# A change to a kernel

A Trainium2 kernel in raw Bass. Each change is traced through the code before it is run; then its result is given, and at the end why.

## The inputs

The reference program's inputs, by name, type and shape:

~~~text
L0_attn_x: float32 [16, 256, 128]
L0_attn_W_qkv: float32 [384, 128]
L0_attn_W_out: float32 [128, 128]
L0_ffn_centroids: float32 [16, 128]
L0_ffn_expert_biases: float32 [16]
L0_ffn_Wr: float32 [16, 128, 128]
L0_ffn_br: float32 [16, 128]
L0_ffn_Ws: float32 [2, 128, 128]
L0_ffn_bs: float32 [2, 128]
L1_attn_ln_gamma: float32 [128]
L1_attn_ln_beta: float32 [128]
L1_attn_w_qkv: float32 [128, 3072]
L1_attn_w_out: float32 [1024, 128]
L1_ffn_w1_w: float32 [512, 128]
L1_ffn_w1_s: float32 [512]
L1_ffn_w2_w: float32 [512, 128]
L1_ffn_w2_s: float32 [512]
L1_ffn_h1_w: float32 [512, 512]
L1_ffn_h1_s: float32 [512]
L1_ffn_h2_w: float32 [512, 512]
L1_ffn_h2_s: float32 [512]
L1_ffn_w3_w: float32 [128, 512]
L1_ffn_w3_s: float32 [128]
~~~

## The kernel

This version passes the check below. Parts that the changes do not touch are left out, as marked.

~~~python
import concourse.bass as bass
from concourse import mybir
# ... lines 3 to 8 stand in the diff
    AX = mybir.AxisListType
    P = 128
    SEQS, LEN, E = x.shape
    T = LEN // P
    EPS = 1e-5
    LA_GROUPS, LA_PER_GROUP, LA_D = 4, 4, 8
    LA_HEADS = LA_GROUPS * LA_PER_GROUP
    EXPERTS, PER_BANK = 16, 4
    UNITS_B = T * EXPERTS // PER_BANK
    HEADS, D = 16, 64
    PAIRS = HEADS // 2
    INNER = HEADS * D
    BLK = 512
    BLOCKS = 3 * INNER // BLK
    HID_T = 512 // P
    LAYERS = 4
    CHUNKS = 4
    CHUNK = SEQS * T // CHUNKS
    LA, MOE, SA, FFN = range(LAYERS)
    ctx = ExitStack()
    with ctx:
        def sb(name, shape, dt=F32):
            return ctx.enter_context(nc.sbuf_tensor(name, shape, dt))
        def sem(name):
# ... lines 33 to 39 stand in the diff
        ve = sb("ve", [P, T])
        rstd = sb("rstd", [P, T])
        nhalf = sb("nhalf", [P, CHUNK])
        yn = sb("yn", [P, T, E])
        xa = sb("xa", [P, T, E])
        xn = sb("xn", [P, T, E])
# ... lines 46 to 49 left out
        sm = sb("sm", [P, LA_HEADS, LA_D + 1])
        iota = sb("iota", [P, EXPERTS])
        half = sb("half", [2, P])
        rope = sb("rope", [P, T, 2, 2, D])
        la_qkv = sb("la_qkv", [P, 3 * E])
# ... lines 55 to 61 stand in the diff
        bs = sb("bs", [2, E])
        gb = sb("gb", [P, 2])
        w_qkv = sb("w_qkv", [P, 3 * INNER])
        w_out = sb("w_out", [P, PAIRS, E])
        w1T = sb("w1T", [P, HID_T * P])
        w2T = sb("w2T", [P, HID_T * P])
        h1T = sb("h1T", [P, HID_T, HID_T * P])
        h2T = sb("h2T", [P, HID_T, HID_T * P])
        w3T = sb("w3T", [P, HID_T, E])
        fs = sb("fs", [P, 4, HID_T])
# ... lines 72 to 92 stand in the diff
        NT = Y[:, 256:256 + LEN]
        s_x = [sem(f"s_x{c}") for c in range(CHUNKS)]
        s_ident, s_const = sem("s_ident"), sem("s_const")
# ... lines 96 to 102 stand in the diff
        n_rstd = [sem(f"n_rstd{r}") for r in range(5)]
        n_yn = [sem(f"n_yn{r}") for r in range(5)]
        n_x = [sem(f"n_x{r}") for r in range(5)]
        n_xn = [sem(f"n_xn{r}") for r in range(5)]
        n_u = [sem(f"n_u{r}") for r in range(5)]
        n_tp = [sem(f"n_tp{r}") for r in range(5)]
        n_xnT = [sem(f"n_xnT{r}") for r in range(5)]
        v_chain = [sem(f"v_chain{r}") for r in range(5)]
        p_chain = [sem(f"p_chain{r}") for r in range(5)]
        def reached(count):
            return max(count, 0) if isinstance(count, int) else count
# ... lines 114 to 120 left out
        def i_is(i, *ns):
            return isinstance(i, int) and i in ns
        class Chain:
# ... lines 124 to 134 left out
            def end(self):
                assert self.k == self.n, (self.k, self.n)
# ... lines 137 to 149 left out
        def seq_cols(buf, i):
            return buf[:, bass.ds(i * LEN, LEN)] if not isinstance(i, int) else buf[:, i * LEN:(i + 1) * LEN]
        POST = [0, 1, 1, 1, 1]
        PRE = [1, 1, 2, 1, 0]
        ROUNDS = [a + b for a, b in zip(POST, PRE)]
        def norm_vector(dve, r, ch, y_of, y_count=1):
# ... lines 156 to 162 left out
            def post_stats(i, p):
                dve.wait_ge(y_ready[r - 1], (i + 1) * y_count)
# ... lines 165 to 182 left out
            def pre_apply(k):
                final = k == PRE[r] - 1
                def piece(i, p):
# ... lines 186 to 190 left out
                    for t in range(T):
                        src = tile_of(X, i, t).rearrange("p a e -> p (a e)") if k == 0 else xa[:, t, :]
                        ins = nc.vector.tensor_scalar((xn if final else xa)[:, t, :], src, mv[:, t, 0:1],
                                                      rstd[:, t:t + 1], ALU.subtract, ALU.mult)
# ... lines 195 to 199 left out
            pieces = [post_stats, post_apply] if POST[r] else []
            for k in range(PRE[r]):
                pieces += [pre_stats(k), pre_apply(k)]
            return pieces
        def norm_marks(r):
            return T * ROUNDS[r] + (T if PRE[r] == 2 else 0)
        def norm_pool(pool, r, i, k):
# ... lines 207 to 214 left out
            if k == ROUNDS[r] - 1 and r == 1:
                pool.wait_ge(n_xn[r], i + 1)
                nc.gpsimd.tensor_copy(seq_tiles(U, i), xn[:, :, :]).then_inc(n_u[r], 1)
# ... lines 218 to 223 left out
        def norm_scalar(act, r, i, NT=NT):
            act.wait_ge(n_tp[r], i + 1)
            if r == 2:
                ins = nc.scalar.activation(seq_cols(XnT, i), NT, ACT.Identity, bias=gb[:, 1:2], scale=gb[:, 0:1])
            else:
                ins = nc.scalar.activation(seq_cols(XnT, i), NT, ACT.Copy)
            ins.then_inc(n_xnT[r], 1)
        def layer_begins(eng, l):
            eng.wait_ge(n_xnT[l], SEQS)
# ... lines 233 to 242 stand in the diff
        qk = carve(2, BLK)
# ... lines 244 to 250 stand in the diff
        den = carve(T * LA_HEADS)
        rden = carve(T * LA_HEADS)
        o = carve(T, E)
# ... lines 254 to 256 left out
        STB = TB[:, 256:256 + LA_HEADS * VA]
        SC = bank[4:8]
        N = NB[:, 0:T * LA_HEADS * VA]
        NH = N.rearrange("p (h c) -> p h c", c=VA)
        a_neg, a_exp, a_feat, a_qb, a_kb, a_va = (
            sem(n) for n in ("a_neg", "a_exp", "a_feat", "a_qb", "a_kb", "a_va"))
        a_s, a_m = sem("a_s"), sem("a_m")
        a_kt, a_ktok, a_sg, a_state = (sem(n) for n in ("a_kt", "a_ktok", "a_sg", "a_state"))
        a_nd, a_den, a_rden, a_o, a_ot, a_oT = (
            sem(n) for n in ("a_nd", "a_den", "a_rden", "a_o", "a_ot", "a_oT"))
        G4 = LA_GROUPS
        UNITS_A = 2 * LA_GROUPS
        def la_qk_tensor(pe, i, p):
            pe.wait_ge(x_ready[LA], i + 1)
            pe.wait_ge(a_feat, reached(i))
            nc.tensor.matmul(QKB[:, 0:LEN], la_qkv[:, 0:E], xT[:, p, :], start=True, stop=True)
            nc.tensor.matmul(QKB[:, LEN:2 * LEN], la_qkv[:, E:2 * E], xT[:, p, :], start=True, stop=True)\
                .then_inc(a_qk, 1)
        def la_v_tensor(pe, i, p):
            pe.wait_ge(x_ready[LA], i + 1)
            pe.wait_ge(a_state, reached(i))
            for t in range(T):
                ins = nc.tensor.matmul(TB[:, t * E:(t + 1) * E], xT[:, p, t * P:(t + 1) * P],
                                       la_qkv[:, 2 * E:3 * E], start=True, stop=True)
            ins.then_inc(a_v, 1)
        def la_feat_vector(dve, i, p, part):
            if part == 0:
# ... lines 284 to 295 left out
        def la_v_scalar(act, i, p):
            act.wait_ge(a_v, i + 1)
# ... lines 298 to 319 left out
        def la_mask_vector(dve, i, g, t):
# ... lines 321 to 324 left out
            nc.vector.tensor_tensor(at[:, u % 4, :, :], SC[u % 4][:, :].rearrange("p (j l) -> p j l", j=LA_PER_GROUP),
                                    tri4, ALU.mult).then_inc(a_m, 1)
# ... lines 327 to 331 left out
        def la_ktok_scalar(act, i):
            act.wait_ge(a_kt, i + 1)
            act.wait_ge(a_sg, reached(i))
            nc.scalar.activation(ktok, KTB, ACT.Copy).then_inc(a_ktok, 1)
        def la_state_tensor(pe, i, p):
            pe.wait_ge(a_ktok, i + 1)
            nc.tensor.matmul(STB, ktok, va[:, p, 0, :], start=True, stop=True).then_inc(a_sg, 1)
# ... lines 339 to 378 left out
        def la_turn_scalar(act, i):
            act.wait_ge(a_ot, i + 1)
            act.wait_ge(y_ready[LA], reached(i))
            nc.scalar.activation(oT, TB[:, 0:LEN], ACT.Copy).then_inc(a_oT, 1)
        def la_out_tensor(pe, i):
# ... lines 384 to 387 left out
            ins.then_inc(y_ready[LA], 1)
# ... lines 389 to 394 left out
        z_chain, z_stats, z_ve, z_rstd, z_xn, z_tp, z_xnT = (
            sem(n) for n in ("z_chain", "z_stats", "z_ve", "z_rstd", "z_xn", "z_tp", "z_xnT"))
# ... lines 397 to 406 left out
        def first_apply_vector(dve, c):
# ... lines 408 to 410 left out
            for k in range(CHUNK):
                ins = nc.vector.tensor_scalar(zxn[:, c % 2, k, :], X[:, c * CHUNK + k, :],
                                              zmv[:, c % 2, k, 0:1], zrstd[:, c % 2, k:k + 1],
                                              ALU.subtract, ALU.mult)
# ... lines 415 to 431 left out
        def first_turn_scalar(act, c):
            act.wait_ge(z_tp, c + 1)
            for k in range(2):
                ins = nc.scalar.activation(XnT[:, (2 * c + k) * BLK:(2 * c + k + 1) * BLK],
# ... lines 436 to 442 stand in the diff
        nm = carve(T)
        ez = carve(T, EXPERTS)
# ... lines 445 to 448 left out
        oh = carve(2, T, EXPERTS)
        gates = carve(2, T, EXPERTS)
        gT = carve(2, LEN)[0:EXPERTS, :, :]
        acc = carve(2, T, E)
        tmp = carve(T, PER_BANK, E)
        tsum = carve(T, E)
        ix8 = sb("ix8", [P, T, 8], U32)
        RB, SHB = bank[1], bank[0]
        XB0, XB = bank[2:4], bank[4:8]
        def unit_bank(p, b, t):
            return XB[(p * (UNITS_B - T) + (b - 1) * T + t) % 4] if b else XB0[t]
        b_z, b_nm, b_e, b_g, b_gt, b_gs, b_sh, b_acc = (
            sem(n) for n in ("b_z", "b_nm", "b_e", "b_g", "b_gt", "b_gs", "b_sh", "b_acc"))
        y_ready[MOE] = b_acc
        b_x = sem("b_x")
        b_tmp, b_pair, b_tsum = sem("b_tmp"), sem("b_pair"), sem("b_tsum")
        ACCS = 1 + EXPERTS - PER_BANK + 1
        def added(i, e, t):
            return (i * ACCS + 1 + e - PER_BANK) * T + t + 1
        def moe_router_tensor(pe, i, p):
            pe.wait_ge(x_ready[MOE], i + 1)
            pe.wait_ge(b_gs, reached(i))
            for t in range(T):
                ins = nc.tensor.matmul(RB[:, t * EXPERTS:(t + 1) * EXPERTS], xT[:, p, t * P:(t + 1) * P],
                                       centT[:, :], start=True, stop=True)
            ins.then_inc(b_z, 1)
        def moe_gates_tensor(pe, i, p):
            pe.wait_ge(b_g, i + 1)
            for t in range(T):
                ins = nc.tensor.transpose(RB[0:EXPERTS, 256 + t * P:256 + (t + 1) * P], gates[:, p, t, :],
# ... lines 479 to 481 left out
        def moe_router_vector(dve, ch, i, p, part):
            if part == 0:
                dve.wait_ge(b_z, i + 1)
                bias = ebias[:, :].rearrange("p (o e) -> p o e", o=1).to_broadcast([P, T, EXPERTS])
                dve.wait_ge(b_e, reached(i))
                ch.mark(nc.vector.tensor_tensor(zr, RB[:, 0:T * EXPERTS].rearrange("p (t e) -> p t e", t=T),
# ... lines 488 to 492 left out
                nc.vector.tensor_scalar(nm, t8[:, :, 0], -1.0, None, ALU.mult).then_inc(b_nm, 1)
                for t in range(T):
                    ch.mark(nc.vector.max_index(ix8[:, t, :], t8[:, t, :], zr[:, t, :]))
                ch.need()
                ch.mark(nc.vector.tensor_copy(ixf, ix8[:, :, 0:2]))
# ... lines 498 to 520 left out
        def moe_gates_scalar(act, i, p):
            act.wait_ge(b_gt, i + 1)
            act.wait_ge(b_sh, reached(i - 1))
            nc.scalar.activation(gT[:, p, :], RB[0:EXPERTS, 256:256 + LEN], ACT.Copy).then_inc(b_gs, 1)
# ... lines 525 to 534 left out
        def moe_unit_tensor(pe, i, p, u):
# ... lines 536 to 541 left out
            ins = nc.tensor.matmul(unit_bank(p, b, t)[:, :], xT[:, p, t * P:(t + 1) * P],
                                   WrT[:, b * BLK:(b + 1) * BLK], start=True, stop=True)
            ins.then_inc(b_x, 1)
        def moe_start_vector(dve, i, p):
            dve.wait_ge(b_sh, i + 1)
            for t in range(T):
                nc.vector.tensor_tensor(acc[:, p, t, :], SHB[:, t * E:(t + 1) * E],
                                        tile_of(U, i, t).rearrange("p a e -> p (a e)"), ALU.add)\
                    .then_inc(b_acc, 1)
        def moe_units_vector(dve, i, p, b, half_):
            if half_ == 0:
                for t in range(T):
                    dve.wait_ge(b_x, i * UNITS_B + b * T + t + 1)
            for k in range(half_ * PER_BANK // 2, (half_ + 1) * PER_BANK // 2):
                e = b * PER_BANK + k
                for t in range(T):
                    dve.wait_ge(b_acc, reached(added(i, e - 1, t)))
                    ins = nc.vector.scalar_tensor_tensor(
                        acc[:, p, t, :], unit_bank(p, b, t)[:, k * E:(k + 1) * E], gates[:, p, t, e:e + 1],
                        acc[:, p, t, :], ALU.mult, ALU.add)
                    ins.then_inc(b_acc, 1)
        def moe_block_scalar(act, i, p):
            for t in range(T):
                act.wait_ge(b_x, i * UNITS_B + t + 1)
                if t == 0:
                    act.wait_ge(b_tsum, reached(i))
                for e in range(PER_BANK):
                    ins = nc.scalar.activation(tmp[:, t, e, :], XB0[t][:, e * E:(e + 1) * E], ACT.Copy,
# ... lines 570 to 578 left out
        def moe_end_vector(dve, i, p):
            dve.wait_ge(b_tsum, i + 1)
            dve.wait_ge(b_acc, (i + 1) * T * ACCS - T)
# ... lines 582 to 588 stand in the diff
        pr = carve(2, T, LEN)
        pn = carve(2, T, LEN)
        pT = carve(2, T, LEN)
        oTs = carve(2, PAIRS, LEN)
        rc = carve(2, BLK)
        rs_ = carve(2, BLK)
        rq = carve(2, BLK)
        nmax = carve(HEADS, T)
        psum_ = carve(HEADS, T)
        prec = carve(HEADS, T)
# ... lines 599 to 604 stand in the diff
        c_mul = sem("c_mul")
        c_rope = sem("c_rope")
        slots = [[] for _ in range(HEADS)]
        for t in range(T):
            for b in range(BLOCKS):
                slots[t * BLOCKS + b].append(("rope" if b < 4 else "v", t, b))
                if b < 4:
                    slots[t * BLOCKS + b + 3].append(("turn", t, b))
        order = [u for s in slots for u in s]
        JUNITS = len(order)
        place = {u: k for k, u in enumerate(order)}
        ROPES, TURNS = 4 * T, JUNITS - 4 * T
# ... lines 617 to 622 stand in the diff
            bank_ = JB[k % 2]
            if order[(k - 2) % JUNITS][0] == "rope":
                pe.wait_ge(c_jv, reached(i * ROPES + jcount(k - 1, ("rope",))))
            else:
                pe.wait_ge(c_js, reached(i * TURNS + jcount(k - 1, ("v", "turn"))))
            if kind == "turn":
                pe.wait_ge(c_rope, i * ROPES + 4 * t + b + 1)
                for q in range(4):
                    ins = nc.tensor.transpose(bank_[:, q * P:(q + 1) * P], rq[:, b % 2, q * P:(q + 1) * P],
# ... lines 632 to 640 stand in the diff
            if kind != "rope":
                return
            k = place[unit]
            ru = 4 * t + b
            dve.wait_ge(c_junit, i * JUNITS + k + 1)
            dve.wait_ge(c_rope, reached(i * ROPES + ru - 1))
            src = JB[k % 2][:, :].rearrange("p (h s d) -> p h s d", s=2, d=D // 2)
            def table(m):
                return rope[:, t, b // 2, m, :].rearrange("p (o s d) -> p o s d", o=1, s=2)\
                    .to_broadcast([P, BLK // D, 2, D // 2])
            dst = [a[:, b % 2, :].rearrange("p (h s d) -> p h s d", s=2, d=D // 2) for a in (rc, rs_)]
            nc.vector.tensor_tensor(dst[0], src, table(0), ALU.mult)
            nc.vector.tensor_tensor(dst[1], src[:, :, ::-1, :], table(1), ALU.mult).then_inc(c_jv, 1)
        def sa_unit_pool(pool, i, p, unit):
# ... lines 655 to 659 left out
            before = ("turn", t, b - 2) if b >= 2 else ("turn", (t - 1) % T, b + 2)
            back = 0 if b >= 2 or t > 0 else 1
            pool.wait_ge(c_junit, reached((i - back) * JUNITS + place[before] + 1))
            nc.gpsimd.tensor_tensor(rq[:, b % 2, :], rc[:, b % 2, :], rs_[:, b % 2, :], ALU.add)\
                .then_inc(c_rope, 1)
        def sa_unit_scalar(act, i, p, unit):
# ... lines 666 to 668 left out
            k = place[unit]
            act.wait_ge(c_junit, i * JUNITS + k + 1)
            bank_ = JB[k % 2]
            if kind == "v":
                dst = V[:, p, t, (b - 4) * BLK:(b - 3) * BLK]
                src = bank_[:, :]
            else:
                dst = (QT if b < 2 else KT)[:, p, 4 * (b % 2):4 * (b % 2) + 4, t * P:(t + 1) * P]
                src = bank_[:, :].rearrange("p (q l) -> p q l", q=4)
            nc.scalar.activation(dst, src, ACT.Copy).then_inc(c_js, 1)
        def sa_scores_tensor(pe, i, p, h):
            n = i * HEADS + h
# ... lines 681 to 703 left out
        def sa_norm_vector(dve, i, h):
# ... lines 705 to 709 left out
            for t in range(T):
                ins = nc.vector.tensor_scalar(pn[:, h % 2, t, :], pr[:, h % 2, t, :], prec[:, h, t:t + 1], None,
                                              ALU.mult)
            ins.then_inc(c_pn, 1)
        def sa_turn_tensor(pe, i, h):
            n = i * HEADS + h
# ... lines 716 to 722 left out
        def sa_turn_scalar(act, i, h):
            n = i * HEADS + h
            act.wait_ge(c_t, n + 1)
            act.wait_ge(c_v, reached(n - 1))
            nc.scalar.activation(pT[:, h % 2, :, :], PB[h % 2][:, :].rearrange("p (t q) -> p t q", t=T), ACT.Copy)\
                .then_inc(c_pte, 1)
        def sa_pv_tensor(pe, i, p, h):
            n = i * HEADS + h
            pe.wait_ge(c_pte, n + 1)
            if h % 2 == 0:
                pe.wait_ge(c_oe, reached(i * PAIRS + h // 2))
            rows = slice(D * (h % 2), D * (h % 2) + D)
# ... lines 735 to 738 left out
        def sa_pv_scalar(act, i, p, h):
            act.wait_ge(c_v, i * HEADS + h + 1)
            act.wait_ge(y_ready[SA], reached(i - 1))
            nc.scalar.activation(oTs[:, p, h // 2, :], OB[:, 0:LEN], ACT.Copy).then_inc(c_oe, 1)
        def sa_out_tensor(pe, i, p):
            pe.wait_ge(c_oe, (i + 1) * PAIRS)
            pe.wait_ge(n_xnT[3], reached(i))
            for t in range(T):
                for q in range(PAIRS):
                    ins = nc.tensor.matmul(Yt[:, t, :], oTs[:, p, q, t * P:(t + 1) * P], w_out[:, q, :],
                                           start=(q == 0), stop=(q == PAIRS - 1))
            ins.then_inc(y_ready[SA], 1)
        NORM_LAG, TURN_LAG, PV_LAG = 1, 2, 3
# ... lines 752 to 767 stand in the diff
        GB, UB = (bank[1], bank[3]), (bank[2], bank[4])
# ... lines 769 to 783 stand in the diff
                act.wait_ge(d_g, 2 * i + m + 1)
                act.wait_ge(d_gg, reached(2 * (i - 1) + m + 1))
                for k in range(2):
                    ob = 2 * m + k
# ... lines 788 to 794 stand in the diff
                nc.vector.scalar_tensor_tensor(gg[:, m, :, :].rearrange("p k l -> p (k l)"),
                                               tg[:, m, :, :].rearrange("p k l -> p (k l)"), 1.0, GB[m][:, :],
# ... lines 797 to 819 stand in the diff
            xv = x.rearrange("b (t p) e -> p (b t) e", p=P)
            ov = out.rearrange("b (t p) e -> p (b t) e", p=P)
            for c in range(CHUNKS):
                part = slice(c * CHUNK, (c + 1) * CHUNK)
                sp.dma_start(X[:, part, :], xv[:, part, :]).then_inc(s_x[c], 16)
# ... lines 825 to 829 left out
            sp.dma_start(la_qkv[:, :], w["L0_attn_W_qkv"]).then_inc(s_w[LA], 16)
            sp.dma_start(la_out[:, :], w["L0_attn_W_out"]).then_inc(s_w[LA], 16)
            for dst, src in ((centT[:, :], w["L0_ffn_centroids"]), (WrT[:, :], w["L0_ffn_Wr"]),
                             (br[:, :], w["L0_ffn_br"]), (WsT[:, :, :], w["L0_ffn_Ws"]), (bs[:, :], w["L0_ffn_bs"]),
                             (ebias[:, :], w["L0_ffn_expert_biases"].to_broadcast([P, EXPERTS]))):
                sp.dma_start(dst, src).then_inc(s_w[MOE], 16)
            for dst, src in ((gb[:, 0:1], w["L1_attn_ln_gamma"]), (gb[:, 1:2], w["L1_attn_ln_beta"]),
                             (w_qkv[:, :], w["L1_attn_w_qkv"]),
                             (w_out[:, :, :], w["L1_attn_w_out"].rearrange("(q p) e -> p q e", p=P))):
                sp.dma_start(dst, src).then_inc(s_w[SA], 16)
            for dst, src in ((w1T[:, :], w["L1_ffn_w1_w"]), (w2T[:, :], w["L1_ffn_w2_w"]),
                             (h1T[:, :, :], w["L1_ffn_h1_w"].rearrange("(k p) o -> p k o", p=P)),
                             (h2T[:, :, :], w["L1_ffn_h2_w"].rearrange("(k p) o -> p k o", p=P)),
                             (w3T[:, :, :], w["L1_ffn_w3_w"].rearrange("(k p) o -> p k o", p=P)),
                             (fs[:, :, :], w["L1_ffn_scales"]),
                             (s3[:, :], w["L1_ffn_w3_s"].to_broadcast([P, E]))):
                sp.dma_start(dst, src).then_inc(s_w[FFN], 16)
# ... lines 847 to 851 left out
        def _(pool):
# ... lines 853 to 857 left out
            pool_xT(pool, LA, 0, 0)
            pool_xT(pool, LA, 1, 1)
            def la_step(i, p):
                if not i_is(i, 0, 1):
                    norm_pool(pool, 1, i - LA_LAG, 0)
                if i_is(i, 0):
# ... lines 864 to 869 stand in the diff
            for i in range(SEQS - LA_LAG, SEQS):
                for k in range(ROUNDS[1]):
                    norm_pool(pool, 1, i, k)
            layer_begins(pool, MOE)
            pool_xT(pool, MOE, 0, 0)
            pool_xT(pool, MOE, 1, 1)
            def moe_step(i, p):
                moe_block_pool(pool, i)
                for k in range(ROUNDS[2]):
                    if k == ROUNDS[2] - 1 and not i_is(i, SEQS - 2, SEQS - 1):
                        pool_xT(pool, MOE, i + 2, p)
                    if not i_is(i, 0):
                        norm_pool(pool, 2, i - 1, k)
            over_sequences(pool, moe_step)
# ... lines 884 to 896 stand in the diff
                            sa_unit_pool(pool, i + 1, 1 - p, u)
                    if h in SA_ROUND_SLOTS and not (i_is(i, 0)):
                        norm_pool(pool, 3, i - 1, SA_ROUND_SLOTS.index(h))
            over_sequences(pool, sa_step)
# ... lines 901 to 910 stand in the diff
            norm_pool(pool, 4, SEQS - 1, 0)
        @block.vector
        def _(dve):
            chains = [Chain(dve, v_chain[r], n) for r, n in enumerate(
                (norm_marks(0), norm_marks(1), norm_marks(2), norm_marks(3), norm_marks(4)))]
            def run_piece(r, pieces, k, i, p):
                ch = chains[r]
                if k == 0:
                    ch.begin(i)
# ... lines 920 to 926 stand in the diff
                    first_stats_vector(dve, c + 1)
                first_apply_vector(dve, c)
            dve.wait_ge(s_const, 16 * 7)
            for part in range(2):
                la_feat_vector(dve, 0, 0, part)
            n1 = norm_vector(dve, 1, chains[1], lambda p: Yt)
            def la_step(i, p):
                more, live = not i_is(i, SEQS - 1, SEQS), not i_is(i, SEQS)
                for g in range(LA_GROUPS):
# ... lines 936 to 941 left out
                    if g == 1 and more:
                        la_feat_vector(dve, i + 1, 1 - p, 0)
                    if not i_is(i, 0, 1):
                        run_piece(1, n1, g, i - LA_LAG, p)
                    if live:
                        la_mask_vector(dve, i, g, 1)
                    if g == 2 and more:
# ... lines 949 to 951 left out
            for k in range(len(n1)):
                run_piece(1, n1, k, SEQS - 1, 1)
            layer_begins(dve, MOE)
            dve.wait_ge(s_w[MOE], 16 * 6)
            nc.vector.tensor_tensor(Wsh[:, :], WsT[:, 0, :], WsT[:, 1, :], ALU.add).then_inc(s_wsh, 1)
            dve.wait_ge(s_wsh, 1)
            nc.vector.tensor_scalar(Wsh[:, :], Wsh[:, :], 0.5, None, ALU.mult).then_inc(s_wsh, 1)
            rch = Chain(dve, b_rch, MOE_ROUTER_MARKS)
            rch.begin(0)
            for part in range(2):
                moe_router_vector(dve, rch, 0, 0, part)
            rch.end()
            n2 = norm_vector(dve, 2, chains[2], lambda p: acc[:, p, :, :], T * ACCS)
            def moe_step(i, p):
                moe_start_vector(dve, i, p)
                for slot, works in enumerate(MOE_SLOTS):
                    moe_units_vector(dve, i, p, 1 + slot // 2, slot % 2)
                    for what, part in works:
                        if what == "norm" and not i_is(i, 0):
                            run_piece(2, n2, part, i - 1, 1 - p)
                        if what == "router" and not i_is(i, SEQS - 1):
                            if part == 0:
                                rch.begin(i + 1)
                            moe_router_vector(dve, rch, i + 1, 1 - p, part)
                moe_end_vector(dve, i, p)
            over_sequences(dve, moe_step)
# ... lines 978 to 985 stand in the diff
                if at:
                    sa_norm_vector(dve, at[0], at[2])
                if not i_is(i, SEQS):
                    sa_max_vector(dve, i, h)
            def sa_step(i, p):
                for h in range(HEADS):
                    sa_slot(i, p, h)
# ... lines 993 to 998 stand in the diff
            for h in range(SA_DRAIN):
                sa_slot(SEQS, 0, h)
            for k in range(len(n3)):
                run_piece(3, n3, k, SEQS - 1, 1)
            layer_begins(dve, FFN)
            dve.wait_ge(s_w[FFN], 16 * 7)
            nc.vector.tensor_scalar(s1h[:, :], fs[:, 0, :], 0.5, None, ALU.mult).then_inc(s_fs, 1)
# ... lines 1006 to 1025 stand in the diff
        def _(act):
            for c in range(CHUNKS):
                first_turn_scalar(act, c)
            act.wait_ge(s_va, 1)
# ... lines 1030 to 1033 left out
            def la_step(i, p):
                more = not i_is(i, SEQS - 1, SEQS)
                if more:
# ... lines 1037 to 1040 left out
                if more:
# ... lines 1042 to 1044 left out
                if more:
# ... lines 1046 to 1049 left out
            layer_begins(act, MOE)
            act.wait_ge(s_w[SA], 16 * 4)
# ... lines 1052 to 1065 left out
            layer_begins(act, SA)
            for u in order:
# ... lines 1068 to 1080 left out
            def sa_step(i, p):
                for h in range(HEADS):
# ... lines 1083 to 1085 left out
            over_sequences(act, sa_step)
            for h in range(SA_DRAIN):
                sa_slot(SEQS, 0, h)
# ... lines 1089 to 1095 stand in the diff
                    for k in range(2):
                        ob = 2 * m + k
                        ins = nc.scalar.activation(dst[:, ob, :], HB[m][:, k * LEN:(k + 1) * LEN], ACT.Gelu,
# ... lines 1099 to 1105 stand in the diff
                act.wait_ge(d_y, reached(i))
                gelu(i, 1, f2, d_m2, d_a2)
            over_sequences(act, ffn_step)
        @block.tensor
        def _(pe):
# ... lines 1111 to 1114 left out
            pe.wait_ge(s_w[LA], 32)
# ... lines 1116 to 1118 left out
            def la_step(i, p):
                more, live = not i_is(i, SEQS - 1, SEQS), not i_is(i, SEQS)
                for g in range(LA_GROUPS):
# ... lines 1122 to 1132 left out
                    if g == 0 and more:
                        la_qk_tensor(pe, i + 1, 1 - p)
                    if g == 1 and more:
# ... lines 1136 to 1138 left out
                if more:
# ... lines 1140 to 1146 left out
            layer_begins(pe, MOE)
            pe.wait_ge(s_w[MOE], 16 * 6)
# ... lines 1149 to 1157 left out
            def moe_step(i, p):
                more = not i_is(i, SEQS - 1)
                if more:
# ... lines 1161 to 1165 left out
                if more:
# ... lines 1167 to 1171 left out
            over_sequences(pe, moe_step, 4)
            norm_tensor(pe, 2, SEQS - 2)
# ... lines 1174 to 1179 stand in the diff
                if not i_is(i, SEQS):
                    sa_scores_tensor(pe, i, p, h)
# ... lines 1182 to 1192 left out
            def sa_step(i, p):
                for h in range(HEADS):
# ... lines 1195 to 1198 left out
            for h in range(SA_DRAIN):
                sa_slot(SEQS, 0, h)
# ... lines 1201 to 1222 stand in the diff
    "L0_ffn_centroids": lambda a: a.T,
    "L0_ffn_expert_biases": lambda a: a[None, :],
    "L0_ffn_Wr": lambda a: a.transpose(2, 0, 1).reshape(a.shape[2], -1),
# ... lines 1226 to 1239 left out
def _constants(np):
# ... lines 1241 to 1250 left out
    c["half"] = np.full((2, 128), 0.5, f)
# ... lines 1252 to 1260 left out
def kernel(**inputs):
# ... lines 1262 to 1276 left out
    shape = inputs["L0_attn_x"].shape
# ... lines 1278 to 1281 left out
~~~

## The check

Each version is built for the chip and then run in the instruction-level simulator with its race detector on. The run must end, and the outputs must be finite and agree with the reference within bounds. A version can fail by a data race, a semaphore race, a deadlock, NaN or inf, wrong values, a read of memory that it has not written, or a refusal by the build. The simulator fills memory that was never written with NaN and refuses most reads of bytes that still belong to an earlier tile. The race detector takes semaphore waits and drains, with what follows from them, as order. Queue order serves between TensorE's matmuls and transposes, except in the row-tile case below; on another engine it does not order a compute instruction's write after an earlier compute instruction's read, whatever the distance. It also counts as data races, when nothing orders them, two engines on one PSUM bank and 32-partition quadrant, reads included; two matmuls from different row tiles of one tiling mode into one bank and quadrant; and two Pool instructions in which different Q7 cores both read or both write the same 16 partitions, the cores being counted from each operand's start partition. A wait on an engine's compute instruction covers its earlier compute instructions. Most reads of SBUF or PSUM bytes last written under another tensor's name are refused, padding included.

## Change 1, to the kernel above

~~~diff
--- before.py
+++ after.py
@@ -3,6 +3,7 @@
 from contextlib import ExitStack
 def block_kernel(nc, x, w, const, out):
     F32 = mybir.dt.float32
+    F32R = mybir.dt.float32r
     U32 = mybir.dt.uint32
     ALU = mybir.AluOpType
     ACT = mybir.ActivationFunctionType
@@ -33,7 +34,6 @@
             return ctx.enter_context(nc.semaphore(name))
         X = sb("X", [P, SEQS * T, E])
         XnT = sb("XnT", [P, SEQS * LEN])
-        U = sb("U", [P, SEQS * T, E])
         xT = sb("xT", [P, 2, LEN])
         stat = sb("stat", [P, T, 6])
         mv = sb("mv", [P, T, 2])
@@ -55,7 +55,6 @@
         la_out = sb("la_out", [P, E])
         centT = sb("centT", [P, EXPERTS])
         ebias = sb("ebias", [P, EXPERTS])
-        WrT = sb("WrT", [P, EXPERTS * E])
         br = sb("br", [EXPERTS, E])
         WsT = sb("WsT", [P, 2, E])
         Wsh = sb("Wsh", [P, E])
@@ -72,21 +71,48 @@
         s1h = sb("s1h", [P, HID_T])
         s12 = sb("s12", [P, HID_T])
         s3 = sb("s3", [P, E])
-        WORK = 2 * (2 * PAIRS * LEN + T * INNER) + 3 * 2 * LEN * 2 + 2 * PAIRS * LEN + 6 * BLK + 8 * HEADS
-        work = sb("work", [P, WORK])
-        top = [0]
-        def carve(*shape):
-            n = 1
-            for s in shape:
-                n *= s
-            a = work[:, top[0]:top[0] + n]
-            top[0] += n
-            assert top[0] <= WORK
-            names = "abcde"[:len(shape)]
-            if len(shape) > 1:
-                a = a.rearrange(f"p ({' '.join(names)}) -> p {' '.join(names)}",
-                                **{c: s for c, s in zip(names, shape)})
-            return a
+        first_set, second_set, third_set = ExitStack(), ExitStack(), ExitStack()
+        def carver(work, size):
+            top = [0]
+            def carve(*shape):
+                n = 1
+                for s in shape:
+                    n *= s
+                a = work[:, top[0]:top[0] + n]
+                top[0] += n
+                assert top[0] <= size
+                names = "abcde"[:len(shape)]
+                if len(shape) > 1:
+                    a = a.rearrange(f"p ({' '.join(names)}) -> p {' '.join(names)}",
+                                    **{c: s for c, s in zip(names, shape)})
+                return a
+            return carve
+        FIRST = 11900
+        U = first_set.enter_context(nc.sbuf_tensor("U", [P, SEQS * T, E], F32))
+        WrT = first_set.enter_context(nc.sbuf_tensor("WrT", [P, EXPERTS * E], F32))
+        work = first_set.enter_context(nc.sbuf_tensor("work", [P, FIRST], F32))
+        first_set.close()
+        SECOND = 2 * (2 * PAIRS * LEN + T * INNER) + 3 * 2 * LEN * 2 + 2 * PAIRS * LEN + 6 * BLK + 8 * HEADS
+        assert SECOND >= SEQS * T * E + EXPERTS * E + FIRST
+        work2 = second_set.enter_context(nc.sbuf_tensor("work2", [P, SECOND], F32))
+        w_hi = second_set.enter_context(nc.sbuf_tensor("w_hi", [P, 3 * INNER], F32R))
+        w_lo = second_set.enter_context(nc.sbuf_tensor("w_lo", [P, 3 * INNER], F32R))
+        sx_hi = second_set.enter_context(nc.sbuf_tensor("sx_hi", [P, LEN], F32R))
+        sx_lo = second_set.enter_context(nc.sbuf_tensor("sx_lo", [P, LEN], F32R))
+        second_set.close()
+        THIRD = 2 * 2 * 2 * LEN + 3 * HID_T * LEN + 2 * T * E
+        work3 = third_set.enter_context(nc.sbuf_tensor("work3", [P, THIRD], F32))
+        def pair(name, *shape):
+            return [third_set.enter_context(nc.sbuf_tensor(f"{name}_{part}", [P, *shape], F32R))
+                    for part in ("hi", "lo")]
+        w1S, w2S = pair("w1", HID_T * P), pair("w2", HID_T * P)
+        h1S, h2S = pair("h1", HID_T, HID_T * P), pair("h2", HID_T, HID_T * P)
+        xS, hS, f1S = pair("fx", LEN), pair("fh", HID_T, LEN), pair("ff", HID_T, LEN)
+        third_set.close()
+        def split_product(out, a, b, start, stop):
+            for k, (x_, y_) in enumerate(((a[1], b[0]), (a[0], b[1]), (a[0], b[0]))):
+                ins = nc.tensor.matmul(out, x_, y_, start=start and k == 0, stop=stop and k == 2)
+            return ins
         bank = [ctx.enter_context(nc.psum_tensor(f"bank{b}", [P, BLK], F32)) for b in range(8)]
         Y = bank[0]
         Yt = Y[:, 0:T * E].rearrange("p (t e) -> p t e", t=T)
@@ -96,7 +122,7 @@
         s_w = [sem(f"s_w{l}") for l in range(LAYERS)]
         s_out = sem("s_out")
         s_nhalf, s_va, s_wsh, s_fs, b_rch = (sem(n) for n in ("s_nhalf", "s_va", "s_wsh", "s_fs", "b_rch"))
-        x_ready = [sem(f"x_ready{l}") for l in range(LAYERS)]
+        x_ready = [sem(f"x_ready{l}") for l in (LA, MOE)]
         a_qk, a_v = sem("a_qk"), sem("a_v")
         y_ready = [sem(f"y_ready{l}") for l in range(LAYERS)]
         n_stats = [sem(f"n_stats{r}") for r in range(5)]
@@ -233,10 +259,10 @@
             if l == 1:
                 eng.wait_ge(n_u[1], SEQS)
         def pool_xT(pool, l, i, p):
-            last_use, per_seq = ((a_v, 1), (b_x, UNITS_B), (c_junit, JUNITS), (d_u, 2))[l]
+            last_use, per_seq = ((a_v, 1), (b_x, UNITS_B))[l]
             pool.wait_ge(last_use, reached(per_seq * (i - 1)))
             nc.gpsimd.tensor_copy(xT[:, p, :], seq_cols(XnT, i)).then_inc(x_ready[l], 1)
-        top[0] = 0
+        carve = carver(work, FIRST)
         VA = LA_D + 1
         neg = carve(BLK)
         ex = carve(BLK)
@@ -244,7 +270,6 @@
         qblk = carve(2, LA_PER_GROUP, LEN)
         kblk = carve(2, LA_GROUPS, LEN)
         va = carve(2, T, LA_HEADS * VA)
-        va_all = work[:, top[0] - 2 * T * LA_HEADS * VA:top[0]]
         at = carve(4, LA_PER_GROUP, P)
         ktok = carve(P)
         state = carve(LA_HEADS * VA)
@@ -436,7 +461,7 @@
                                            ZB[2 * (c % 2) + k][:, :], ACT.Copy)
             ins.then_inc(z_xnT, 1)
         LA_LAG = 2
-        top[0] = 0
+        carve = carver(work, FIRST)
         zr = carve(T, EXPERTS)
         t8 = carve(T, 8)
         ixf = carve(T, 2)
@@ -582,7 +607,7 @@
             nc.vector.tensor_tensor(acc[:, p, :, :], acc[:, p, :, :], tsum, ALU.add).then_inc(b_acc, T)
         MOE_SLOTS = ((("norm", 0),), (("router", 0), ("norm", 1)), (("norm", 2),), (("router", 1), ("norm", 3)),
                      (("norm", 4),), (("norm", 5),))
-        top[0] = 0
+        carve = carver(work2, SECOND)
         QT = carve(2, PAIRS, LEN)
         KT = carve(2, PAIRS, LEN)
         V = carve(2, T, INNER)
@@ -599,6 +624,7 @@
         SB_, PB, OB, JB = bank[1:3], bank[3:5], bank[5], bank[6:8]
         c_s, c_max, c_exp, c_rec, c_pn, c_t, c_pte, c_v, c_oe = (
             sem(n) for n in ("c_s", "c_max", "c_exp", "c_rec", "c_pn", "c_t", "c_pte", "c_v", "c_oe"))
+        c_whi, c_w, c_xhi, c_x = (sem(n) for n in ("c_whi", "c_w", "c_xhi", "c_x"))
         c_junit = sem("c_junit")
         c_jv = sem("c_jv")
         c_js = sem("c_js")
@@ -617,6 +643,21 @@
         def jcount(k, kinds):
             whole = sum(u[0] in kinds for u in order)
             return (k // JUNITS) * whole + sum(u[0] in kinds for u in order[:k % JUNITS])
+        PROJECTIONS = T * BLOCKS
+        LAST_PROJECTION = max(place[u] for u in order if u[0] != "turn")
+        def sa_weights_pool(pool, part):
+            for b in range(BLOCKS):
+                c = slice(b * BLK, (b + 1) * BLK)
+                if part == 0:
+                    nc.gpsimd.tensor_copy(w_hi[:, c], w_qkv[:, c]).then_inc(c_whi, 1)
+                else:
+                    pool.wait_ge(c_whi, b + 1)
+                    nc.gpsimd.tensor_tensor(w_lo[:, c], w_qkv[:, c], w_hi[:, c], ALU.subtract).then_inc(c_w, 1)
+        def sa_input_vector(dve, i):
+            dve.wait_ge(c_junit, reached((i - 1) * JUNITS + LAST_PROJECTION + 1))
+            nc.vector.tensor_copy(sx_hi[:, :], seq_cols(XnT, i)).then_inc(c_xhi, 1)
+            dve.wait_ge(c_xhi, i + 1)
+            nc.vector.tensor_tensor(sx_lo[:, :], seq_cols(XnT, i), sx_hi[:, :], ALU.subtract).then_inc(c_x, 1)
         def sa_unit_tensor(pe, i, p, unit):
             kind, t, b = unit
             k = place[unit]
@@ -632,9 +673,10 @@
                                               ident[:, :])
             else:
                 if k == 0:
-                    pe.wait_ge(x_ready[SA], i + 1)
-                ins = nc.tensor.matmul(bank_[:, :], xT[:, p, t * P:(t + 1) * P], w_qkv[:, b * BLK:(b + 1) * BLK],
-                                       start=True, stop=True)
+                    pe.wait_ge(c_x, i + 1)
+                tokens, columns = slice(t * P, (t + 1) * P), slice(b * BLK, (b + 1) * BLK)
+                ins = split_product(bank_[:, :], (sx_hi[:, tokens], sx_lo[:, tokens]),
+                                    (w_hi[:, columns], w_lo[:, columns]), True, True)
             ins.then_inc(c_junit, 1)
         def sa_unit_vector(dve, i, p, unit):
             kind, t, b = unit
@@ -752,16 +794,17 @@
         SA_OUT_SLOT = 4
         SA_PIECE_SLOTS = (5, 7, 9, 11)
         SA_ROUND_SLOTS = (5, 9)
+        SA_INPUT_SLOT = 13
         SA_NORM_SLOT = 14
         SA_DRAIN = SA_OUT_SLOT + 1
         def lagged(i, p, h, lag):
             if h >= lag:
                 return None if i_is(i, SEQS) else (i, p, h - lag)
             return None if i_is(i, 0) else (i - 1, 1 - p, h - lag + HEADS)
-        top[0] = 0
+        carve = carver(work3, THIRD)
         tg = carve(2, 2, LEN)
         gg = carve(2, 2, LEN)
-        hT = carve(2, HID_T, LEN)
+        hT = carve(HID_T, LEN)
         f1 = carve(HID_T, LEN)
         f2 = carve(HID_T, LEN)
         yf = carve(2, T, E)
@@ -769,15 +812,39 @@
         HB = bank[5:7]
         d_g, d_u, d_tanh, d_gg, d_h, d_m1, d_a1, d_m2, d_a2, d_y = (
             sem(n) for n in ("d_g", "d_u", "d_tanh", "d_gg", "d_h", "d_m1", "d_a1", "d_m2", "d_a2", "d_y"))
-        def ffn_in_tensor(pe, i, p):
-            pe.wait_ge(x_ready[FFN], i + 1)
+        d_whi, d_w, d_xhi, d_x, d_hhi, d_hs, d_fhi, d_fs = (
+            sem(n) for n in ("d_whi", "d_w", "d_xhi", "d_x", "d_hhi", "d_hs", "d_fhi", "d_fs"))
+        ffn_weights = [(w1T[:, :], w1S[0][:, :], w1S[1][:, :]), (w2T[:, :], w2S[0][:, :], w2S[1][:, :])]
+        for full, parts in ((h1T, h1S), (h2T, h2S)):
+            ffn_weights += [(full[:, k, :], parts[0][:, k, :], parts[1][:, k, :]) for k in range(HID_T)]
+        def ffn_weights_scalar(act, pieces):
+            for k in pieces:
+                nc.scalar.activation(ffn_weights[k][1], ffn_weights[k][0], ACT.Copy).then_inc(d_whi, 1)
+        def ffn_weights_vector(dve, pieces):
+            for k in pieces:
+                full, hi, lo = ffn_weights[k]
+                dve.wait_ge(d_whi, k + 1)
+                nc.vector.tensor_tensor(lo, full, hi, ALU.subtract).then_inc(d_w, 1)
+        def ffn_input_vector(dve, i):
+            dve.wait_ge(d_u, reached(2 * i))
+            nc.vector.tensor_copy(xS[0][:, :], seq_cols(XnT, i)).then_inc(d_xhi, 1)
+            dve.wait_ge(d_xhi, i + 1)
+            nc.vector.tensor_tensor(xS[1][:, :], seq_cols(XnT, i), xS[0][:, :], ALU.subtract).then_inc(d_x, 1)
+        def ffn_split_vector(dve, i, m, full, parts, hi_done, done):
+            b = slice(2 * m, 2 * m + 2)
+            nc.vector.tensor_copy(parts[0][:, b, :], full[:, b, :]).then_inc(hi_done, 1)
+            dve.wait_ge(hi_done, 2 * i + m + 1)
+            nc.vector.tensor_tensor(parts[1][:, b, :], full[:, b, :], parts[0][:, b, :], ALU.subtract)\
+                .then_inc(done, 1)
+        def ffn_in_tensor(pe, i):
+            pe.wait_ge(d_x, i + 1)
             for m in range(2):
-                for banks, wT, done, empty in ((GB, w1T, d_g, d_gg), (UB, w2T, d_u, d_h)):
+                for banks, wS, done, empty in ((GB, w1S, d_g, d_gg), (UB, w2S, d_u, d_h)):
                     pe.wait_ge(empty, reached(2 * (i - 1) + m + 1))
                     for k in range(2):
-                        ob = 2 * m + k
-                        ins = nc.tensor.matmul(banks[m][:, k * LEN:(k + 1) * LEN], wT[:, ob * P:(ob + 1) * P],
-                                               xT[:, p, :], start=True, stop=True)
+                        o = slice((2 * m + k) * P, (2 * m + k + 1) * P)
+                        ins = split_product(banks[m][:, k * LEN:(k + 1) * LEN], (wS[0][:, o], wS[1][:, o]),
+                                            (xS[0][:, :], xS[1][:, :]), True, True)
                     ins.then_inc(done, 1)
         def ffn_in_scalar(act, i):
             for m in range(2):
@@ -788,7 +855,7 @@
                     ins = nc.scalar.activation(tg[:, m, k, :], GB[m][:, k * LEN:(k + 1) * LEN], ACT.Tanh,
                                                scale=s1h[:, ob:ob + 1])
                 ins.then_inc(d_tanh, 1)
-        def ffn_in_vector(dve, i, p):
+        def ffn_in_vector(dve, i):
             for m in range(2):
                 dve.wait_ge(d_tanh, 2 * i + m + 1)
                 dve.wait_ge(d_h, reached(2 * (i - 1) + m + 1))
@@ -797,23 +864,38 @@
                                                ALU.add, ALU.mult).then_inc(d_gg, 1)
                 dve.wait_ge(d_gg, 2 * i + m + 1)
                 dve.wait_ge(d_u, 2 * i + m + 1)
-                if m == 0:
-                    dve.wait_ge(d_m1, reached(2 * (i - 1)))
+                dve.wait_ge(d_hs, reached(2 * (i - 1) + m + 1))
                 for k in range(2):
                     ob = 2 * m + k
-                    ins = nc.vector.scalar_tensor_tensor(hT[:, p, ob, :], UB[m][:, k * LEN:(k + 1) * LEN],
+                    ins = nc.vector.scalar_tensor_tensor(hT[:, ob, :], UB[m][:, k * LEN:(k + 1) * LEN],
                                                          s12[:, ob:ob + 1], gg[:, m, k, :], ALU.mult, ALU.mult)
                 ins.then_inc(d_h, 1)
-        def ffn_product(pe, src, wT, written, emptied, base):
+                dve.wait_ge(d_h, 2 * i + m + 1)
+                if m == 0:
+                    dve.wait_ge(d_m1, reached(2 * i))
+                ffn_split_vector(dve, i, m, hT, hS, d_hhi, d_hs)
+        def ffn_product(pe, src, wS, written, emptied, base):
             for m in range(2):
                 pe.wait_ge(emptied, reached(base + m + 1))
                 for k in range(2):
-                    ob = 2 * m + k
+                    o = slice((2 * m + k) * P, (2 * m + k + 1) * P)
                     for kb in range(HID_T):
-                        ins = nc.tensor.matmul(HB[m][:, k * LEN:(k + 1) * LEN],
-                                               wT[:, kb, ob * P:(ob + 1) * P], src[:, kb, :],
-                                               start=(kb == 0), stop=(kb == HID_T - 1))
+                        ins = split_product(HB[m][:, k * LEN:(k + 1) * LEN], (wS[0][:, kb, o], wS[1][:, kb, o]),
+                                            (src[0][:, kb, :], src[1][:, kb, :]), kb == 0, kb == HID_T - 1)
                 ins.then_inc(written, 1)
+        def ffn_out_tensor(pe, i):
+            pe.wait_ge(d_a2, 2 * (i + 1))
+            pe.wait_ge(y_ready[FFN], reached(i))
+            for t in range(T):
+                for kb in range(HID_T):
+                    ins = nc.tensor.matmul(Yt[:, t, :], f2[:, kb, t * P:(t + 1) * P], w3T[:, kb, :],
+                                           start=(kb == 0), stop=(kb == HID_T - 1))
+            ins.then_inc(d_y, 1)
+        def ffn_out_vector(dve, i, p):
+            dve.wait_ge(d_y, i + 1)
+            nc.vector.tensor_tensor(yf[:, p, :, :], Yt,
+                                    s3[:, :].rearrange("p (o e) -> p o e", o=1).to_broadcast([P, T, E]), ALU.mult)\
+                .then_inc(y_ready[FFN], 1)
         block = ctx.enter_context(nc.Block())
         @block.sync
         def _(sp):
@@ -864,6 +946,9 @@
                     pool.wait_ge(z_xnT, CHUNKS)
                 if not i_is(i, SEQS - 2, SEQS - 1):
                     pool_xT(pool, LA, i + 2, p)
+                if i_is(i, 0, 1):
+                    pool.wait_ge(s_w[SA], 16 * 4)
+                    sa_weights_pool(pool, i)
                 if not i_is(i, 0, 1):
                     norm_pool(pool, 1, i - LA_LAG, 1)
             over_sequences(pool, la_step, 4)
@@ -884,13 +969,10 @@
             for k in range(ROUNDS[2]):
                 norm_pool(pool, 2, SEQS - 1, k)
             layer_begins(pool, SA)
-            pool_xT(pool, SA, 0, 0)
             for u in order:
                 sa_unit_pool(pool, 0, 0, u)
             def sa_step(i, p):
                 more = not (i_is(i, SEQS - 1))
-                if more:
-                    pool_xT(pool, SA, i + 1, 1 - p)
                 for h in range(HEADS):
                     if more:
                         for u in slots[h]:
@@ -901,10 +983,7 @@
             for k in range(ROUNDS[3]):
                 norm_pool(pool, 3, SEQS - 1, k)
             layer_begins(pool, FFN)
-            pool_xT(pool, FFN, 0, 0)
             def ffn_step(i, p):
-                if not (i_is(i, SEQS - 1)):
-                    pool_xT(pool, FFN, i + 1, 1 - p)
                 if not (i_is(i, 0)):
                     norm_pool(pool, 4, i - 1, 0)
             over_sequences(pool, ffn_step)
@@ -920,7 +999,7 @@
                 pieces[k](i, p)
                 if k == len(pieces) - 1:
                     ch.end()
-            nc.vector.memset(va_all, 1.0).then_inc(s_va, 1)
+            nc.vector.memset(va.rearrange("p a t c -> p (a t c)"), 1.0).then_inc(s_va, 1)
             first_stats_vector(dve, 0)
             for c in range(CHUNKS):
                 if c < CHUNKS - 1:
@@ -978,8 +1057,10 @@
             for k in range(len(n2)):
                 run_piece(2, n2, k, SEQS - 1, 1)
             layer_begins(dve, SA)
+            sa_input_vector(dve, 0)
             for u in order:
                 sa_unit_vector(dve, 0, 0, u)
+            sa_input_vector(dve, 1)
             n3 = norm_vector(dve, 3, chains[3], lambda p: Yt)
             def sa_slot(i, p, h):
                 at = lagged(i, p, h, NORM_LAG)
@@ -993,6 +1074,8 @@
                     if not i_is(i, SEQS - 1):
                         for u in slots[h]:
                             sa_unit_vector(dve, i + 1, 1 - p, u)
+                    if h == SA_INPUT_SLOT and not i_is(i, SEQS - 2, SEQS - 1):
+                        sa_input_vector(dve, i + 2)
                     if h in SA_PIECE_SLOTS and not i_is(i, 0):
                         run_piece(3, n3, SA_PIECE_SLOTS.index(h), i - 1, 1 - p)
             over_sequences(dve, sa_step)
@@ -1006,20 +1089,29 @@
             dve.wait_ge(s_fs, 1)
             nc.vector.tensor_tensor(s12[:, :], s1h[:, :], fs[:, 1, :], ALU.mult).then_inc(s_fs, 1)
             dve.wait_ge(s_fs, 2)
-            ffn_in_vector(dve, 0, 0)
+            ffn_input_vector(dve, 0)
+            ffn_weights_vector(dve, range(2 + HID_T))
+            ffn_in_vector(dve, 0)
+            ffn_weights_vector(dve, range(2 + HID_T, 2 + 2 * HID_T))
             n4 = norm_vector(dve, 4, chains[4], lambda p: yf[:, p, :, :])
             def ffn_step(i, p):
-                if not (i_is(i, 0)):
-                    for k in range(len(n4)):
-                        run_piece(4, n4, k, i - 1, 1 - p)
-                if not (i_is(i, SEQS - 1)):
-                    ffn_in_vector(dve, i + 1, 1 - p)
-                dve.wait_ge(d_y, i + 1)
-                nc.vector.tensor_tensor(
-                    yf[:, p, :, :], Yt,
-                    s3[:, :].rearrange("p (o e) -> p o e", o=1).to_broadcast([P, T, E]), ALU.mult)\
-                    .then_inc(y_ready[FFN], 1)
+                more, behind = not i_is(i, SEQS - 1), not i_is(i, 0)
+                if more:
+                    ffn_input_vector(dve, i + 1)
+                for m in range(2):
+                    dve.wait_ge(d_a1, 2 * i + m + 1)
+                    if m == 0:
+                        dve.wait_ge(d_m2, reached(2 * i))
+                    ffn_split_vector(dve, i, m, f1, f1S, d_fhi, d_fs)
+                if behind:
+                    ffn_out_vector(dve, i - 1, 1 - p)
+                    run_piece(4, n4, 0, i - 1, 1 - p)
+                if more:
+                    ffn_in_vector(dve, i + 1)
+                if behind:
+                    run_piece(4, n4, 1, i - 1, 1 - p)
             over_sequences(dve, ffn_step)
+            ffn_out_vector(dve, SEQS - 1, 1)
             for k in range(len(n4)):
                 run_piece(4, n4, k, SEQS - 1, 1)
         @block.scalar
@@ -1089,7 +1181,10 @@
             norm_scalar(act, 3, SEQS - 1)
             layer_begins(act, FFN)
             act.wait_ge(s_fs, 2)
+            act.wait_ge(s_w[FFN], 16 * 7)
+            ffn_weights_scalar(act, range(2 + HID_T))
             ffn_in_scalar(act, 0)
+            ffn_weights_scalar(act, range(2 + HID_T, 2 + 2 * HID_T))
             def gelu(i, product, dst, written, done):
                 for m in range(2):
                     act.wait_ge(written, 2 * i + m + 1)
@@ -1099,7 +1194,7 @@
                                                    scale=fs[:, 2 + product, ob:ob + 1])
                     ins.then_inc(done, 1)
             def ffn_step(i, p):
-                act.wait_ge(d_m2, reached(2 * i))
+                act.wait_ge(d_fs, reached(2 * i))
                 gelu(i, 0, f1, d_m1, d_a1)
                 if not (i_is(i, SEQS - 1)):
                     ffn_in_scalar(act, i + 1)
@@ -1174,6 +1269,7 @@
             norm_tensor(pe, 2, SEQS - 1)
             layer_begins(pe, SA)
             pe.wait_ge(s_w[SA], 16 * 4)
+            pe.wait_ge(c_w, BLOCKS)
             for u in order:
                 sa_unit_tensor(pe, 0, 0, u)
             def sa_slot(i, p, h):
@@ -1201,22 +1297,20 @@
             norm_tensor(pe, 3, SEQS - 1)
             layer_begins(pe, FFN)
             pe.wait_ge(s_w[FFN], 16 * 7)
-            ffn_in_tensor(pe, 0, 0)
+            pe.wait_ge(d_w, 2)
+            ffn_in_tensor(pe, 0)
+            pe.wait_ge(d_w, 2 + 2 * HID_T)
             def ffn_step(i, p):
-                pe.wait_ge(d_h, 2 * (i + 1))
-                ffn_product(pe, hT[:, p, :, :], h1T, d_m1, d_a2, 2 * (i - 1))
-                if not (i_is(i, SEQS - 1)):
-                    ffn_in_tensor(pe, i + 1, 1 - p)
-                pe.wait_ge(d_a1, 2 * (i + 1))
-                ffn_product(pe, f1, h2T, d_m2, d_a1, 2 * i)
-                pe.wait_ge(d_a2, 2 * (i + 1))
-                pe.wait_ge(y_ready[FFN], reached(i))
-                for t in range(T):
-                    for kb in range(HID_T):
-                        ins = nc.tensor.matmul(Yt[:, t, :], f2[:, kb, t * P:(t + 1) * P], w3T[:, kb, :],
-                                               start=(kb == 0), stop=(kb == HID_T - 1))
-                ins.then_inc(d_y, 1)
+                pe.wait_ge(d_hs, 2 * (i + 1))
+                ffn_product(pe, hS, h1S, d_m1, d_a2, 2 * (i - 1))
+                if not i_is(i, 0):
+                    ffn_out_tensor(pe, i - 1)
+                if not i_is(i, SEQS - 1):
+                    ffn_in_tensor(pe, i + 1)
+                pe.wait_ge(d_fs, 2 * (i + 1))
+                ffn_product(pe, f1S, h2S, d_m2, d_a1, 2 * i)
             over_sequences(pe, ffn_step)
+            ffn_out_tensor(pe, SEQS - 1)
 _WEIGHTS = {
     "L0_attn_W_qkv": lambda a: a.T,
     "L0_attn_W_out": lambda a: a.T,
~~~

### Trace

1. Diff in order.
- F32R dtype is added. U, WrT and `work` leave `ctx` for `first_set`. `carver` replaces `top`.
- `second_set` holds `work2`, `w_hi`, `w_lo`, `sx_hi`, `sx_lo`. `third_set` holds `work3` and the hi/lo pairs. Each set is closed during setup.
- `split_product` issues three matmuls. `x_ready` shrinks to LA and MOE. `va_all` goes and the memset uses `va`.
- SA: `sa_weights_pool`, `sa_input_vector`, semaphores c_whi, c_w, c_xhi, c_x, and slot 13.
- FFN: hT becomes single, hS/f1S/xS splits are added, the out projection lags by one sequence, and d_* semaphores are added.
- Pool: SA and FFN `pool_xT` calls are removed. Vector, Scalar and PE drivers are adjusted.

2. Shapes. `QKB[:, LEN:2 * LEN]` in a 512-column bank and `Y[:, 256:256 + LEN]` fit LEN=256, so T=2. `XnT[:, (2c+k)*BLK...]` with k<2 and four chunks gives 4096 tokens, so SEQS=16, CHUNK=8. E=128.

3. Sizes in floats. U = 16·2·128 = 4096, WrT = 2048, FIRST = 11900; sum 18044. SECOND = 12288+3072+4096+3072+128 = 22656, so the assert holds. Printed LA carves (neg 512, ex 512, qk 1024, qblk 2048, kblk 2048, va 576, at 2048, ktok 128, state 144, den and rden 64, o 256) are 9360; some carves stand in left-out lines. THIRD = 2048+3072+512 = 5632, equal to tg, gg, hT, f1, f2 at 1024 each plus yf 512. The whole third set is 5632+2048+8192+512+2048+2048 = 20480, less than 22656, so it lies inside `work2`.

4. Space. The second set is (22656+6144+512)·4 = 117248 bytes. The printed permanent tensors add to about 21370 floats, or 85480 bytes. That leaves about 10 KB of the about 208 KiB usable for four unseen lines, so the exact total cannot be formed. No refusal follows.

5. Does `w_hi`, written by Pool in LA step 0, hit U, WrT or `work`? It starts 22656 floats above the base, while the first set ends at 18044. Pool waits `s_w[SA], 16 * 4` before reading `w_qkv`, and `pool.wait_ge(c_whi, b + 1)` covers each lo part. PE waits `c_w, BLOCKS`. This closes.

6. Which allocations come after the closes? A closed context frees its bytes, and the three sets share one base only through that rule. Without reuse, 72176 + 117248 + 81920 bytes plus the permanent 85 KB would exceed the partition. So after `third_set.close()` the next free SBUF byte is that base, where U begins.

7. A later printed line is `ix8 = sb("ix8", [P, T, 8], U32)`, in the MOE section, unchanged. `sb` enters `nc.sbuf_tensor` on `ctx` at that moment, after all three closes. It needs 64 bytes. In the old code nothing had been freed, so it stood above everything. Now it is placed at the base: bytes 0 to 63, which are U's tile 0, columns 0 to 15. Could left-out lines 389 to 406 allocate other `sb` tensors first and shift it? The z buffers are about 2·8·128 = 2048 floats plus roughly 160 of statistics; even then ix8 would sit near float 2200, still inside U's 4096. The suspicion stands either way.

8. Trace of U. Pool writes it in LA: `nc.gpsimd.tensor_copy(seq_tiles(U, i), xn[:, :, :]).then_inc(n_u[r], 1)`. MOE begins with `eng.wait_ge(n_u[1], SEQS)`, so all 16 copies are complete. DVE then runs `moe_router_vector(dve, rch, 0, 0, part)`, whose `max_index(ix8[:, t, :], ...)` writes ix8 for t=0 and 1. These follow the U writes by that wait, so they overwrite U[:, 0, 0:16].

9. The read. `moe_start_vector(dve, 0, 0)` waits `b_sh, 1` and adds `tile_of(U, i, t)` for i=0, t=0, which includes columns 0 to 15. These were last written under the name ix8, so the check refuses the read. Is it a race first? `ch.need()` stands between `max_index` and the copy that reads ix8; the gates follow from the router, and b_sh follows the gates through PE, so the ix8 write is ordered before the read. The Pool write is ordered too. The event is therefore a stale-name read rather than an unordered pair.

10. Does an earlier read of ix8 fail? `tensor_copy(ixf, ix8[:, :, 0:2])` reads bytes just written under ix8, so it is legal. During LA nothing writes ix8.

11. SA waits. `sa_input_vector(1)` waits for c_junit at LAST_PROJECTION+1, posted by PE in its prologue. The slot-13 call for i+2 waits `(i+1)*JUNITS+LAST_PROJECTION+1`; the last projection, t=1 b=5, is in slot 11, and PE reaches it without needing DVE's slot 13. For i=13 it prepares sequence 15, and i=14 and 15 are skipped. Counts agree.

12. FFN order. DVE step i splits f1 after d_a1; PE posts d_fs-gated product two last. In step 0, PE product one needs d_hs=2 from `ffn_in_vector(0)`, then `ffn_in_tensor(1)` needs d_x=2, which DVE gives first in step 0. Middle step 7: `ffn_out_tensor(6)` needs d_a2=14, finished by Scalar in step 6. Last: `ffn_out_tensor(15)` needs d_a2=32, then DVE's trailing `ffn_out_vector` follows. hS overwrite waits `d_m1, reached(2*i)`; f1S waits d_m2; f2 waits `d_y, reached(i)`. No cycle appears.

13. Reuse by the third set starts after `n_xnT[3]` reaches 16, which follows the last SA output, so `work2` readers are done. F32R operands on both matmul sides with fp32 PSUM output show no conflict with a printed rule.

14. Weighing. The other new overlaps close by sizes or layer waits. The certain fault is ix8 allocated after the closes on U's bytes. It is met at the first MOE sequence on every schedule, as a read of U bytes that belong to ix8; wrong values would be the lesser alternative. The forecast is a refused read.

Verdict before the run: it reads memory that it has not written, or goes out of bounds (chance of passing: 8 in 100).

### Result

The version read memory that it had not written, or went out of bounds.

~~~text
RuntimeError: Attempt to read data for sbuf tensor U (id: 45) accessed memory that's potentially conflicting with
  - ix8 (line 32, 
~~~

## Trying a fix

Steps 6 to 9 found it. The message names both tensors: `U` is the one read, and `ix8` the one in conflict. The number 32 is most likely the `return` in `sb`; the text is cut there. `ix8` must be allocated before the three sets.

~~~diff
--- before.py
+++ after.py
@@ -72,4 +72,5 @@
         s12 = sb("s12", [P, HID_T])
         s3 = sb("s3", [P, E])
+        ix8 = sb("ix8", [P, T, 8], U32)
         first_set, second_set, third_set = ExitStack(), ExitStack(), ExitStack()
         def carver(work, size):
@@ -478,5 +479,4 @@
         tmp = carve(T, PER_BANK, E)
         tsum = carve(T, E)
-        ix8 = sb("ix8", [P, T, 8], U32)
         RB, SHB = bank[1], bank[0]
         XB0, XB = bank[2:4], bank[4:8]
~~~

`ix8` becomes permanent below the common base, so no set can reach its bytes. Every set moves up by 64 bytes, which the roughly 10 KB of estimated room should absorb. No count changes. No other late `sb` is printed; the z buffers are likely carved from `work`, as 11900 floats leave room. The main risk is a later SA or FFN fault that this stop at MOE hid, although the waits recounted there close. Chance of passing: 77 in 100.

The patched version passed the check.

The run confirms that the overlap was the only fault the check finds; the patched version was not run on a chip. The patch cures it: `ix8` keeps its own bytes, no wait is added, and the splits and shared sets all stay. It gives up 64 bytes per partition of the room left for the sets. The forecast's placing of the z buffers in `work` is a guess at left-out lines, which the pass does not prove.

## Why change 1 failed

The rule that decides is the check's: most reads of bytes last written under another tensor's name are refused, and this read of `U` is one of them. In the kernel before the change no SBUF allocation had been closed when `ix8` was made, and `U` was a permanent `sb` tensor, so the two could not share bytes.

A chip would be harmed too: by the code, the indices replace live `U` values that are added into `acc`. The size of the output error was not run.

The trace in hindsight. The trace's forecast was right. Steps 6 and 7 decided it: the three sets close first, and `ix8` is allocated afterwards.

Step 4's "about 21370 floats, or 85480 bytes" holds: the printed permanent tensors add to 21366 floats, or 85464 bytes, without padding. About 10 KB remains, as it says.

Steps 7 and 8 rest on left-out lines for the offset. "overwrite U[:, 0, 0:16]" holds only if nothing else is allocated first, and with it "at the first MOE sequence" in step 14. The message shows only that `U` and `ix8` conflict. Step 9's order through `b_sh` also rests partly on left-out lines.

The patched version settles the doubts of steps 4, 5, 11, 12 and 13 for the simulator; it keeps those lines and moves only `ix8`.

To carry over. When long-lived tensors move into a scope that is closed during setup, list every allocation that still comes after the close and compare its lifetime with the freed tensors. A small unchanged line such as `ix8` can land on bytes whose data is still to be read.
